# A change to a kernel

A Trainium2 kernel in raw Bass for eight cores. Each change is traced through the code before it is run; then its result is given, and at the end why.

## The inputs

From the reference program:

~~~python
kernel_name = 'mk_adj_preln_d1_adj_r2_b5b278'
_drawn_inputs = setup_inputs
def setup_inputs(seed: int=0):
    np.random.seed(seed)
    _w = jnp.asarray
    def _rec_inputs():
        import jax
        import jax.numpy as jnp
        _gk = jax.random.key(seed)
        x = -0.0001538 + 1 * jax.random.normal(jax.random.fold_in(_gk, 1), (8, 1024, 384), jnp.float32)
        _a = jax.random.bernoulli(jax.random.fold_in(_gk, 2), 0.00195312, (8, 1024, 1024))
        _af = _a.astype(jnp.float32)
        _af = _af * jax.random.uniform(jax.random.fold_in(_gk, 3), (8, 1024, 1024), jnp.float32, 0.05, 0.999992)
        adj = _af
        return (x, adj)
    x, adj = _rec_inputs()
    def _L0_gnn_setup():
        import jax, jax.numpy as jnp
        import numpy as np
        B, N, D, H = (8, 512, 384, 12)
        HD = D // H
        def _split_heads(x):
            b, n, _ = x.shape
            return x.reshape(b, n, H, HD).transpose(0, 2, 1, 3)
        key = jax.random.key(seed)
        ks = jax.random.split(key, 10)
        input_graph = jax.random.normal(ks[0], (B, N, D), dtype=jnp.float32)
        u = jax.random.uniform(ks[1], (B, N, N), dtype=jnp.float32)
        keep = jax.random.uniform(ks[2], (B, N, N)) < 0.15
        adj = jnp.where(keep, u, 0.0)
        s = 1.0 / np.sqrt(D)
        Wq = jax.random.normal(ks[3], (D, D), dtype=jnp.float32) * s
        bq = jnp.zeros((D,), dtype=jnp.float32)
        Wk = jax.random.normal(ks[4], (D, D), dtype=jnp.float32) * s
        bk = jnp.zeros((D,), dtype=jnp.float32)
        Wv = jax.random.normal(ks[5], (D, D), dtype=jnp.float32) * s
        bv = jnp.zeros((D,), dtype=jnp.float32)
        beta = jnp.asarray(0.1, dtype=jnp.float32)
        return {'input_graph': input_graph, 'adj': adj, 'Wq': Wq, 'bq': bq, 'Wk': Wk, 'bk': bk, 'Wv': Wv, 'bv': bv, 'beta': beta}
    _L0_gnn_all = _L0_gnn_setup()
    _L0_gnn_in = {k: v for k, v in _L0_gnn_all.items() if k in ('Wq', 'bq', 'Wk', 'bk', 'Wv', 'bv', 'beta')}
    del _L0_gnn_all
    return {'x': x, 'adj': adj, 'L0_gnn_Wq': _L0_gnn_in['Wq'], 'L0_gnn_bq': _L0_gnn_in['bq'], 'L0_gnn_Wk': _L0_gnn_in['Wk'], 'L0_gnn_bk': _L0_gnn_in['bk'], 'L0_gnn_Wv': _L0_gnn_in['Wv'], 'L0_gnn_bv': _L0_gnn_in['bv'], 'L0_gnn_beta': _L0_gnn_in['beta']}
def setup_inputs(seed=0):
    import zlib
    import numpy as np
    out = dict(_drawn_inputs(seed))
    spreads = {'L0_gnn_bq': (0.0, 0.776), 'L0_gnn_bk': (0.0, 0.8), 'L0_gnn_bv': (0.0, 0.1)}
    factors = {}
    for name, (base, spread) in spreads.items():
        noise = np.random.default_rng([zlib.crc32(name.encode()), seed]).standard_normal(out[name].shape)
        drawn = base * np.exp(spread * noise) if base else spread * noise
        out[name] = jnp.asarray(drawn.astype(out[name].dtype))
    for name, factor in factors.items():
        out[name] = (out[name] * factor).astype(out[name].dtype)
    return out
~~~

## The kernel

This version passes the check below.

~~~python
import math
from contextlib import ExitStack
import concourse.bass as bass
from concourse import mybir
B, N, D, H = 8, 1024, 384, 12
HD = D // H
P = 128
NT = N // P
KC = D // P
GH = P // HD
NG = H // GH
CW = 512
NHALF = N // CW
TPH = CW // P
EPS = 1e-5
SCALE = 1.0 / math.sqrt(HD)
MASKED = 9.0e15
BIG = 3.0e38
TERMS = ((0, 0), (1, 0), (0, 1))
SK = len(TERMS) * HD
PAIR = 2
PAIRS = NT // PAIR
S_SLOTS = 2
P_SLOTS = 4
T_SLOTS = 2 * GH
UNITS = H * NT
PAIR_UNITS = PAIR * H
GROUP_UNITS = PAIR * GH
GROUPS = UNITS // GROUP_UNITS
BLOCKS = 2 * KC * NHALF
K_BLOCKS = KC * NHALF
LAST_UNITS = UNITS - GROUP_UNITS
ROUND = 4
ROUNDS = UNITS // ROUND
WEIGH_FROM = 3
BLOCKED = GROUPS - 2
BATCHES = ((0, NG), (NG, 2 * NG), (2 * NG, 3 * NG), (3 * NG, BLOCKED))
RELAYED = 16 * GH * GH
T_BANKS = 3
K0, K1, Q0, Q1 = range(4)
BLOCK_ORDER = ((K0, 0), (Q0, 0), (K0, 1), (Q0, 1), (K1, 0), (K1, 1), (K0, 2), (K1, 2), (Q0, 2),
               (Q1, 0), (Q1, 1), (Q1, 2))
FIRST_OF_HALF1 = BLOCK_ORDER.index((K1, 0))
TURN_DURING = BLOCK_ORDER.index((Q0, 1))
LOW_LAST = (0, 2, 1)
FIRST_TILES = 2
W_PIECES = ((0, 1), (1, KC))
ADD_FROM = (0, 0, 0, 1, 1, len(BATCHES))
LATE_V = 2
EARLY_BLOCKS = BLOCKS - KC
STD_TILES = ((0, 2), (2, TPH), (TPH, NT))
WARM_UP = 12
WARM_AFTER = (0, 7)
X_TILES = ((0, 1), (1, 2), (2, 3), (3, TPH), (TPH, 6), (6, NT))
DMA = 16
STACKED = DMA * len(TERMS)
DVE_MASKS = 2
def piece(c):
    return 0 if c == 0 else 1
def unit(u):
    pair, r = divmod(u, PAIR_UNITS)
    h, s = divmod(r, PAIR)
    if u >= LAST_UNITS:
        s, j = divmod(u - LAST_UNITS, GH)
        h = H - GH + j
    return PAIR * pair + s, h, s
def turned_to(u):
    t, h, s = unit(u)
    return (t // PAIR * H + h) % T_SLOTS, s
def visit(q):
    w = q - WEIGH_FROM
    return divmod(w, 2) if 0 <= w < 2 * (GROUPS - 1) else None
def finished(q):
    n, half = divmod(q - WEIGH_FROM, 2)
    return n if half == 1 and 0 <= n < GROUPS - 1 else None
def turned_order():
    order = []
    def turn(u, half):
        if 0 <= u < UNITS:
            order.append((u, half))
    for q in range(ROUNDS):
        u = ROUND * q
        turn(u - 3, 0)
        turn(u - 3, 1)
        turn(u - 2, 0)
        turn(u - 1, 0)
        turn(u - 2, 1)
        turn(u - 1, 1)
        turn(u, 0)
        turn(u, 1)
    for u in range(UNITS - 3, UNITS):
        turn(u, 0)
        turn(u, 1)
    banks, last, here = {}, {}, {}
    for i, turned in enumerate(order):
        b = i % T_BANKS
        banks[turned], last[turned] = b, here.get(b)
        here[b] = turned
    return banks, last
T_BANK, T_BEFORE = turned_order()
def gnn_layer_kernel(nc, x, adj, Wq, bq, Wk, bk, Wv, bv, beta, out):
    fp32, f32r = mybir.dt.float32, mybir.dt.float32r
    ALU, ACT = mybir.AluOpType, mybir.ActivationFunctionType
    x_t = x.rearrange("(t p) d -> p t d", p=P)
    ctx = ExitStack()
    with ctx:
        def sb(name, shape, where=ctx):
            return where.enter_context(nc.sbuf_tensor(name, shape, fp32))
        def bank(name, banks=1):
            return ctx.enter_context(nc.psum_tensor(name, [P, banks, CW], fp32))
        def sem(name):
            return ctx.enter_context(nc.semaphore(name))
        ident = sb("ident", [P, P])
        b_k, nbq = (sb(n, [P, KC]) for n in ("b_k", "nbq"))
        b_rows = sb("b_rows", [2 * KC, P])
        b_v = sb("b_v", [P, D])
        nbeta = sb("nbeta", [P, 1])
        stats = sb("stats", [P, NT, 6])
        mv = sb("mv", [P, NT, 2])
        veps, rstd, expo = (sb(n, [P, NT]) for n in ("veps", "rstd", "expo"))
        v = sb("v", [P, NT, D])
        adj_t = sb("adj_t", [P, N])
        mask = [sb(f"mask{i}", [P, N]) for i in range(2 * PAIR)]
        adj_early = mask[DVE_MASKS:2 * DVE_MASKS]
        nmax = [sb(f"nmax{i}", [P, PAIR, H]) for i in range(2)]
        rsum = [sb(f"rsum{i}", [P, GH, NG, PAIR]) for i in range(2)]
        rinv = sb("rinv", [P, GH, NG, PAIR])
        r_block = sb("r_block", [P, GH, NG, PAIR])
        oT = [sb(f"oT{i}", [P, PAIR, P]) for i in range(2)]
        o_sb = sb("o_sb", [P, NG, PAIR * P])
        x_res = sb("x_res", [P, NG, PAIR * GH, HD])
        x_last = x_res[:, BLOCKED % NG:].rearrange("p s b d -> p s (b d)")
        xb = sb("xb", [P, NT, D])
        ks = sb("ks", [SK, H, N])
        with ExitStack() as early:
            w_raw = [sb(f"w_raw{i}", [P, KC, D], early) for i in range(3)]
        qs = sb("qs", [SK, H, CW])
        with ExitStack() as early:
            wk = sb("wk", [P, 2, KC, D], early)
            k_stage = [sb("k_stage0", [P, 2, N], early)]
            hT0 = sb("hT0", [P, 2, KC, TPH, P], early)
            wv = sb("wv", [P, 2, KC, D], early)
            k_stage += [sb("k_stage1", [P, 2, N], early)]
            sb("unused", [P, CW], early)
            hT1 = sb("hT1", [P, 2, KC, TPH, P], early)
            wq = sb("wq", [P, 2, KC, D], early)
            k_stage += [sb("k_stage2", [P, 2, N], early)]
        q_stage = xb[:].rearrange("p t d -> p (t d)").rearrange("p (c s n) -> p c s n", s=2, c=KC)
        with ExitStack() as units:
            prob = [sb(f"prob{i}", [P, N], units) for i in range(P_SLOTS)]
            pT = [sb(f"pT{i}", [P, NT, PAIR, P], units) for i in range(T_SLOTS)]
        pT = pT[:4] + pT[-1:] + pT[4:-1]
        def stage(s, c, part):
            return k_stage[c][:, part, CW * s:CW * (s + 1)] if s < Q0 else q_stage[:, c, part]
        def h_half(part, i, half):
            return (hT0, hT1)[half][:, part, i]
        def h_tile(part, t):
            return (hT0, hT1)[t // TPH][:, part, :, t % TPH]
        ps_s = bank("ps_s", 2 * S_SLOTS)
        ps_t = [bank(f"ps_t{i}") for i in range(T_BANKS)]
        ps_o = bank("ps_o")
        ps_h = (*ps_t, ps_o)
        ps_v = (ps_o, ps_t[2])
        def kq_bank(m):
            return ps_s[:, m % 4] if m < EARLY_BLOCKS else ps_o[:, 0]
        x_ld = [sem(f"x_ld{i}") for i in range(len(X_TILES))]
        wk_ld, wq_ld = ([sem(f"{n}_ld{i}") for i in range(len(W_PIECES))] for n in ("wk", "wq"))
        wv_ld = sem("wv_ld")
        b_ld, bv_ld, beta_ld = sem("b_ld"), sem("bv_ld"), sem("beta_ld")
        b_mm, b_moved = sem("b_mm"), sem("b_moved")
        c_set = sem("c_set")
        c_neg = sem("c_neg")
        bn_done = sem("bn_done")
        mv_done = sem("mv_done")
        ve_done = sem("ve_done")
        rstd_done = sem("rstd_done")
        xn_done = sem("xn_done")
        ht_mm = sem("ht_mm")
        h_hi, h_lo = sem("h_hi"), sem("h_lo")
        wk_hi, wk_lo, wk_last_lo = sem("wk_hi"), sem("wk_lo"), sem("wk_last_lo")
        wq_hi, wq_lo = sem("wq_hi"), sem("wq_lo")
        wv_hi, wv_lo = sem("wv_hi"), sem("wv_lo")
        kq_mm = sem("kq_mm")
        kq_hi, kq_lo = sem("kq_hi"), sem("kq_lo")
        late_full, late_hi, late_lo = sem("late_full"), sem("late_hi"), sem("late_lo")
        st_k = [[sem(f"st_k{c}{j}") for j in range(GH)] for c in range(KC)]
        st_q0 = [[sem(f"st_q0{c}{j}") for j in range(GH)] for c in range(KC)]
        st_q1 = [sem(f"st_q1{j}") for j in range(GH)]
        v_mm, v_ev = sem("v_mm"), sem("v_ev")
        v_copied, v_biased = sem("v_copied"), sem("v_biased")
        adj_early_ld, adj_ld = sem("adj_early_ld"), sem("adj_ld")
        m_set = sem("m_set")
        m_part = sem("m_part")
        m_done = sem("m_done")
        qk_done = sem("qk_done")
        max_done = sem("max_done")
        exp_done = sem("exp_done")
        t_done = [sem(f"t_done{i}") for i in range(2)]
        pt_moved = [sem(f"pt_moved{i}") for i in range(2)]
        pv_done = sem("pv_done")
        ri_done = sem("ri_done")
        r_ld = sem("r_ld")
        o_done, o_scaled = sem("o_done"), sem("o_scaled")
        o_moved, ot_done, o_divided = sem("o_moved"), sem("ot_done"), sem("o_divided")
        x_added = sem("x_added")
        res_done = sem("res_done")
        last_pv_done, last_o_moved = sem("last_pv_done"), sem("last_o_moved")
        last_ot_done, last_ri_done = sem("last_ot_done"), sem("last_ri_done")
        last_res_done = sem("last_res_done")
        xr_ld, xl_ld = sem("xr_ld"), sem("xl_ld")
        out_st = sem("out_st")
        block = ctx.enter_context(nc.Block())
        def stack_q0(queue, c, j):
            for g, (_, b) in enumerate(TERMS):
                queue.dma_start(qs[HD * g:HD * (g + 1), GH * c + j, :],
                                stage(Q0, c, b)[HD * j:HD * (j + 1)]).then_inc(st_q0[c][j], DMA)
        @block.sync
        def _(sp):
            def load_x(i):
                tiles = slice(*X_TILES[i])
                sp.dma_start(xb[:, tiles, :], x_t[:, tiles, :]).then_inc(x_ld[i], DMA)
            def load_w(i, src, ld, n):
                cols = slice(P * W_PIECES[n][0], P * W_PIECES[n][1])
                sp.dma_start(w_raw[i][:, :, cols], src.rearrange("(c p) n -> p c n", p=P)[:, :, cols]).then_inc(ld, DMA)
            for i in range(4):
                load_x(i)
            load_w(0, Wk, wk_ld[0], 0)
            load_w(1, Wq, wq_ld[0], 0)
            for i, src in enumerate((bk, bq)):
                sp.dma_start(b_rows[KC * i:KC * (i + 1), :], src.rearrange("(c p) -> c p", p=P)).then_inc(b_ld, DMA)
            load_x(4)
            load_x(5)
            load_w(0, Wk, wk_ld[1], 1)
            load_w(1, Wq, wq_ld[1], 1)
            sp.dma_start(w_raw[2][:], Wv.rearrange("(c p) n -> p c n", p=P)).then_inc(wv_ld, DMA)
            sp.dma_start(nbeta[:], beta.rearrange("(o n) -> o n", o=1).to_broadcast([P, 1])).then_inc(beta_ld, DMA)
            for t in range(DVE_MASKS):
                sp.dma_start(adj_early[t][:], adj[P * t:P * (t + 1), :]).then_inc(adj_early_ld, DMA)
            sp.dma_start(b_v[:], bv.rearrange("(o n) -> o n", o=1).to_broadcast([P, D])).then_inc(bv_ld, DMA)
            def stack_k(c, j):
                for g, (a, _) in enumerate(TERMS):
                    sp.dma_start(ks[HD * g:HD * (g + 1), GH * c + j, :],
                                 k_stage[c][HD * j:HD * (j + 1), a]).then_inc(st_k[c][j], DMA)
            for c in range(KC):
                sp.wait_ge(kq_lo, BLOCK_ORDER.index((K1, c)) + 1)
                for j in range(GH):
                    stack_k(c, j)
            sp.wait_ge(kq_lo, BLOCK_ORDER.index((Q0, KC - 1)) + 1)
            for j in range(GH):
                stack_q0(sp, KC - 1, j)
            def stack_q1(j):
                for g, (_, b) in enumerate(TERMS):
                    sp.dma_start(qs[HD * g:HD * (g + 1), j::GH, :],
                                 q_stage[HD * j:HD * (j + 1), :, b]).then_inc(st_q1[j], DMA)
            def rows(a, pair):
                return a[PAIR * P * pair:PAIR * P * (pair + 1), :]
            def by_block(a, n, j):
                pair, g = divmod(n, NG)
                return rows(a, pair).rearrange("(b r) (g j d) -> g j r b d", r=HD, j=GH, d=HD)[g, j]
            def last_cols(a, first, count):
                cols = slice(first, first + count)
                return rows(a, PAIRS - 1).rearrange("(s p) d -> p s d", p=P)[:, :, cols]
            def load_x_res(i):
                if i > 0:
                    sp.wait_ge(out_st, DMA * GH * BATCHES[i - 1][1])
                for n in range(*BATCHES[i]):
                    for j in range(GH):
                        sp.dma_start(x_res[HD * j:HD * (j + 1), n % NG], by_block(x, n, j)).then_inc(xr_ld, DMA)
            def relay_sums(i):
                here = slice(0, BATCHES[i][1] - BATCHES[i][0])
                sp.wait_ge(ri_done, i + 1)
                if i > 0:
                    sp.wait_ge(o_scaled, BATCHES[i - 1][1])
                for j in range(GH):
                    for b in range(GH):
                        sp.dma_start(r_block[HD * j:HD * (j + 1), b, here],
                                     rinv[HD * b:HD * (b + 1), j, here]).then_inc(r_ld, DMA)
            def store(i):
                sp.wait_ge(res_done, i + 1)
                for n in range(*BATCHES[i]):
                    for j in range(GH):
                        sp.dma_start(by_block(out, n, j), x_res[HD * j:HD * (j + 1), n % NG]).then_inc(out_st, DMA)
            for i in range(len(BATCHES)):
                load_x_res(i)
                if i == PAIRS - 1:
                    sp.dma_start(x_last, last_cols(x, D - 2 * P, 2 * P)).then_inc(xl_ld, DMA)
                if i == 1:
                    for j in range(GH):
                        sp.wait_ge(qk_done, PAIR_UNITS + PAIR * (H - GH + j + 1))
                        if j == 0:
                            sp.wait_ge(late_lo, KC)
                        stack_q1(j)
                relay_sums(i)
                store(i)
            sp.wait_ge(x_added, 1)
            sp.dma_start(last_cols(out, D - 2 * P, P), x_last[:, :, 0:P]).then_inc(out_st, DMA)
            for s in range(PAIR):
                sp.wait_ge(last_res_done, GH * (s + 1))
                sp.dma_start(last_cols(out, D - P, P)[:, s], x_last[:, s, P:2 * P]).then_inc(out_st, DMA)
            sp.wait_ge(out_st, DMA * (GH * BLOCKED + 1 + PAIR))
        @block.gpsimd
        def _(pool):
            nc.gpsimd.memset(ident[:], 0.0).then_inc(c_set, 1)
            nc.gpsimd.memset(expo[:], -0.5).then_inc(c_set, 1)
            pool.wait_ge(c_set, 2)
            nc.gpsimd.affine_select(out=ident[:], in_=ident[:], compare_op=ALU.not_equal, fill=1.0, base=0,
                                    pattern=[[-1, P]], channel_multiplier=1).then_inc(c_set, 1)
            def load_adj(t):
                pool.dma_start(adj_t[:], adj[P * t:P * (t + 1), :]).then_inc(adj_ld, DMA)
            def invert_std(i):
                part = slice(*STD_TILES[i])
                pool.wait_ge(ve_done, i + 1)
                nc.gpsimd.tensor_tensor(rstd[:, part], veps[:, part], expo[:, part], ALU.pow).then_inc(rstd_done, 1)
            invert_std(0)
            invert_std(1)
            invert_std(2)
            pool.wait_ge(wk_hi, len(W_PIECES))
            pool.wait_ge(xn_done, NT)
            cols = slice(P * (KC - 1), P * KC)
            nc.gpsimd.tensor_tensor(wk[:, 1, :, cols].bitcast(f32r), w_raw[0][:, :, cols], wk[:, 0, :, cols],
                                    ALU.subtract).then_inc(wk_last_lo, 1)
            load_adj(DVE_MASKS)
            for c in range(KC - 1):
                pool.wait_ge(kq_lo, BLOCK_ORDER.index((Q0, c)) + 1)
                if c == 0:
                    pool.wait_ge(wk_lo, KC - 1)
                    pool.wait_ge(wk_last_lo, 1)
                    pool.wait_ge(wq_lo, KC)
                else:
                    pool.wait_ge(wv_lo, 1)
                for j in range(GH):
                    stack_q0(pool, c, j)
            def add_x(i):
                first, stop = BATCHES[i]
                pool.wait_ge(r_ld, RELAYED * (i + 1))
                for n in range(first, stop):
                    o = o_sb[:, n % NG].rearrange("p (s b d) -> p s b d", s=PAIR, d=HD)
                    pool.wait_ge(o_done, n + 1)
                    nc.gpsimd.tensor_tensor(o, o, r_block[:, :, n % NG].rearrange("p b s -> p s b").unsqueeze(3).to_broadcast([P, PAIR, GH, HD]),
                                            ALU.mult).then_inc(o_scaled, 1)
                pool.wait_ge(o_scaled, stop)
                pool.wait_ge(xr_ld, DMA * GH * stop)
                cols = x_res[:, 0:stop - first].rearrange("p g b d -> p g (b d)")
                nc.gpsimd.tensor_tensor(cols, o_sb[:, 0:stop - first], cols, ALU.add).then_inc(res_done, 1)
            def add_last_x():
                pool.wait_ge(o_divided, 1)
                pool.wait_ge(xl_ld, DMA)
                cols = x_last[:, :, 0:P]
                nc.gpsimd.tensor_tensor(cols, o_sb[:, BLOCKED % NG].rearrange("p (s n) -> p s n", s=PAIR), cols, ALU.add).then_inc(x_added, 1)
            def finish_late():
                pool.wait_ge(bv_ld, DMA)
                for t in range(NT - LATE_V, NT):
                    pool.wait_ge(v_copied, t - (NT - LATE_V) + 1)
                    nc.gpsimd.tensor_tensor(v[:, t, :], v[:, t, :], b_v[:], ALU.add).then_inc(v_biased, 1)
                for m in range(EARLY_BLOCKS, BLOCKS):
                    s, c = BLOCK_ORDER[m]
                    high, low = stage(s, c, 0), stage(s, c, 1)
                    pool.wait_ge(late_full, m - EARLY_BLOCKS + 1)
                    nc.gpsimd.tensor_copy(high.bitcast(f32r), low).then_inc(late_hi, 1)
                    pool.wait_ge(late_hi, m - EARLY_BLOCKS + 1)
                    nc.gpsimd.tensor_tensor(low.bitcast(f32r), low, high, ALU.subtract).then_inc(late_lo, 1)
            pool.wait_ge(m_done, DVE_MASKS)
            for t in range(DVE_MASKS, NT):
                m = mask[t % (2 * PAIR)]
                pool.wait_ge(adj_ld, DMA * (t - DVE_MASKS + 1))
                if t >= 2 * PAIR:
                    pool.wait_ge(max_done, PAIR_UNITS * (t // PAIR - 1))
                nc.gpsimd.tensor_scalar(m[:], adj_t[:], 0.0, MASKED, ALU.is_le, ALU.mult).then_inc(m_part, 1)
                nc.gpsimd.tensor_scalar(adj_t[:], adj_t[:], nbeta[:, 0:1], None, ALU.mult).then_inc(m_part, 1)
                pool.wait_ge(m_part, 2 * (t - DVE_MASKS) + 2)
                nc.gpsimd.tensor_tensor(m[:], m[:], adj_t[:], ALU.add).then_inc(m_done, 1)
                if t + 1 < NT:
                    pool.wait_ge(m_done, t + 1)
                    load_adj(t + 1)
                if t == DVE_MASKS:
                    finish_late()
                if t + 1 >= 2 * PAIR:
                    for i in range(ADD_FROM[t + 1 - 2 * PAIR], ADD_FROM[t + 2 - 2 * PAIR]):
                        add_x(i)
            add_last_x()
        @block.scalar
        def _(act):
            def split_wk(n):
                cols = slice(P * W_PIECES[n][0], P * W_PIECES[n][1])
                act.wait_ge(wk_ld[n], DMA)
                nc.scalar.copy(wk[:, 0, :, cols].bitcast(f32r), w_raw[0][:, :, cols]).then_inc(wk_hi, 1)
            def split_wq(n):
                cols = slice(P * W_PIECES[n][0], P * W_PIECES[n][1])
                act.wait_ge(wq_ld[n], DMA)
                nc.scalar.activation(wq[:, 0, :, cols].bitcast(f32r), w_raw[1][:, :, cols], ACT.Copy,
                                     scale=-SCALE).then_inc(wq_hi, 1)
            def split_h(t):
                act.wait_ge(ht_mm, t + 1)
                nc.scalar.activation(h_tile(0, t).bitcast(f32r),
                                     ps_h[t % 4][:, 0, 0:D].rearrange("p (c n) -> p c n", c=KC),
                                     ACT.Relu).then_inc(h_hi, 1)
            def stage_high(m):
                s, c = BLOCK_ORDER[m]
                act.wait_ge(kq_mm, m + 1)
                if m == 0:
                    act.wait_ge(b_moved, 2)
                nc.scalar.activation(stage(s, c, 0).bitcast(f32r), kq_bank(m), ACT.Identity,
                                     bias=(b_k if s < Q0 else nbq)[:, c:c + 1]).then_inc(kq_hi, 1)
            split_h(0)
            split_h(1)
            split_wk(0)
            split_h(2)
            split_h(3)
            split_wq(0)
            stage_high(0)
            split_wk(1)
            stage_high(1)
            split_wq(1)
            stage_high(2)
            for t in range(TPH, NT):
                split_h(t)
            act.wait_ge(wv_ld, DMA)
            nc.scalar.copy(wv[:, 0].bitcast(f32r), w_raw[2][:]).then_inc(wv_hi, 1)
            for m in range(3, EARLY_BLOCKS):
                stage_high(m)
            def copy_v(t):
                act.wait_ge(v_mm, t + 1)
                nc.scalar.copy(v[:, t, :], ps_v[t % 2][:, 0, 0:D]).then_inc(v_copied, 1)
            def stage_full(m):
                s, c = BLOCK_ORDER[m]
                act.wait_ge(kq_mm, m + 1)
                for j in range(GH):
                    act.wait_ge(st_q0[c][j], STACKED)
                nc.scalar.activation(stage(s, c, 1), kq_bank(m), ACT.Identity,
                                     bias=nbq[:, c:c + 1]).then_inc(late_full, 1)
            def exponentials(u):
                t, h, s = unit(u)
                pair = t // PAIR
                act.wait_ge(max_done, u + 1)
                if u % PAIR_UNITS == 0 and pair >= 2:
                    act.wait_ge(ri_done, pair - 1)
                p = prob[u % P_SLOTS]
                nc.scalar.activation(p[:], p[:], ACT.Exp, bias=nmax[pair % 2][:, s, h:h + 1], scale=-1.0,
                                     accum_out=rsum[pair % 2][:, h % GH, h // GH, s:s + 1]).then_inc(exp_done, 1)
            def move_pt(u, half):
                act.wait_ge(t_done[half], u + 1)
                if u >= 2 * GROUP_UNITS:
                    act.wait_ge(pv_done, u // GROUP_UNITS - 1)
                if u in (4, 8):
                    for j in range(GH):
                        act.wait_ge(st_k[u // 4][j], STACKED)
                slot, s = turned_to(u)
                nc.scalar.copy(pT[slot][:, TPH * half:TPH * (half + 1), s],
                               ps_t[T_BANK[u, half]][:, 0].rearrange("p (k n) -> p k n", k=TPH)).then_inc(pt_moved[half], 1)
            def move_last_o(s):
                act.wait_ge(last_pv_done, s + 1)
                nc.scalar.copy(oT[1][:, s], ps_s[:, s, 0:P]).then_inc(last_o_moved, 1)
            def move(u):
                if u >= 0:
                    move_pt(u, 1)
            for q in range(ROUNDS):
                u = ROUND * q
                exponentials(u)
                if q == 0:
                    copy_v(NT - LATE_V)
                exponentials(u + 1)
                if q == 0:
                    copy_v(NT - 1)
                if q < WEIGH_FROM:
                    stage_full(EARLY_BLOCKS + q)
                move(u - 2)
                move(u - 1)
                move(u)
                exponentials(u + 2)
                move(u + 1)
                exponentials(u + 3)
            move(UNITS - 2)
            move(UNITS - 1)
            move_last_o(0)
            move_last_o(1)
        @block.vector
        def _(dve):
            def statistics(t):
                for i, (first, _) in enumerate(X_TILES):
                    if t == first:
                        dve.wait_ge(x_ld[i], DMA)
                nc.vector.bn_stats(stats[:, t, :], xb[:, t, :]).then_inc(bn_done, 1)
            def moments(i):
                tiles, part = range(*STD_TILES[i]), slice(*STD_TILES[i])
                for t in tiles:
                    dve.wait_ge(bn_done, t + 1)
                    nc.vector.bn_aggr(mv[:, t, :], stats[:, t, :]).then_inc(mv_done, 1)
                dve.wait_ge(mv_done, part.stop)
                nc.vector.tensor_scalar(veps[:, part], mv[:, part, 1], EPS, None, ALU.add).then_inc(ve_done, 1)
            def normalise(t):
                for i, (first, _) in enumerate(STD_TILES):
                    if t == first:
                        dve.wait_ge(rstd_done, i + 1)
                nc.vector.tensor_scalar(xb[:, t, :], xb[:, t, :], mv[:, t, 0:1], rstd[:, t:t + 1],
                                        ALU.subtract, ALU.mult).then_inc(xn_done, 1)
            def split_h(t):
                dve.wait_ge(h_hi, t + 1)
                nc.vector.scalar_tensor_tensor(h_tile(1, t).bitcast(f32r),
                                               ps_h[t % 4][:, 0, 0:D].rearrange("p (c n) -> p c n", c=KC), 0.0,
                                               h_tile(0, t), ALU.max, ALU.subtract).then_inc(h_lo, 1)
            def stage_low(m):
                s, c = BLOCK_ORDER[m]
                dve.wait_ge(kq_hi, m + 1)
                nc.vector.scalar_tensor_tensor(stage(s, c, 1).bitcast(f32r), kq_bank(m),
                                               (b_k if s < Q0 else nbq)[:, c:c + 1], stage(s, c, 0),
                                               ALU.add, ALU.subtract).then_inc(kq_lo, 1)
            def split_wk(c):
                cols = slice(P * c, P * (c + 1))
                dve.wait_ge(wk_hi, piece(c) + 1)
                nc.vector.tensor_tensor(wk[:, 1, :, cols].bitcast(f32r), w_raw[0][:, :, cols], wk[:, 0, :, cols],
                                        ALU.subtract).then_inc(wk_lo, 1)
            def split_wq(c):
                cols = slice(P * c, P * (c + 1))
                dve.wait_ge(wq_hi, piece(c) + 1)
                nc.vector.scalar_tensor_tensor(wq[:, 1, :, cols].bitcast(f32r), w_raw[1][:, :, cols], -SCALE,
                                               wq[:, 0, :, cols], ALU.mult, ALU.subtract).then_inc(wq_lo, 1)
            def move_v(t):
                dve.wait_ge(v_mm, t + 1)
                nc.vector.tensor_tensor(v[:, t, :], ps_v[t % 2][:, 0, 0:D], b_v[:], ALU.add).then_inc(v_ev, 1)
            def make_mask(t):
                if t == 0:
                    dve.wait_ge(adj_early_ld, DMA * DVE_MASKS)
                nc.vector.tensor_scalar(mask[t][:], adj_early[t][:], 0.0, MASKED, ALU.is_le, ALU.mult).then_inc(m_set, 1)
                dve.wait_ge(m_set, t + 1)
                nc.vector.scalar_tensor_tensor(mask[t][:], adj_early[t][:], nbeta[:, 0:1], mask[t][:],
                                               ALU.mult, ALU.add).then_inc(m_done, 1)
            for i in range(2):
                for t in range(*STD_TILES[i]):
                    statistics(t)
                moments(i)
                if i == 0:
                    normalise(0)
                    normalise(1)
            split_h(0)
            split_h(1)
            normalise(2)
            normalise(3)
            split_wk(0)
            split_h(2)
            split_h(3)
            dve.wait_ge(b_mm, 1)
            nc.vector.tensor_copy(b_k[:], ps_s[:, 3, 0:KC]).then_inc(b_moved, 1)
            nc.vector.tensor_scalar(nbq[:], ps_s[:, 3, KC:2 * KC], -SCALE, None, ALU.mult).then_inc(b_moved, 1)
            statistics(4)
            statistics(5)
            split_wq(0)
            statistics(6)
            statistics(7)
            moments(2)
            split_wk(1)
            for t in range(TPH, NT):
                normalise(t)
            split_wq(1)
            stage_low(0)
            for t in range(TPH, NT):
                split_h(t)
            stage_low(1)
            stage_low(2)
            stage_low(3)
            split_wq(2)
            stage_low(4)
            dve.wait_ge(wv_hi, 1)
            nc.vector.tensor_tensor(wv[:, 1].bitcast(f32r), w_raw[2][:], wv[:, 0], ALU.subtract).then_inc(wv_lo, 1)
            dve.wait_ge(beta_ld, DMA)
            nc.vector.tensor_scalar(nbeta[:], nbeta[:], -1.0, None, ALU.mult).then_inc(c_neg, 1)
            dve.wait_ge(c_neg, 1)
            for m in range(5, EARLY_BLOCKS):
                if m - 5 < DVE_MASKS:
                    make_mask(m - 5)
                stage_low(m)
            dve.wait_ge(bv_ld, DMA)
            for t in range(NT - LATE_V):
                move_v(t)
            def masked_max(u):
                t, h, s = unit(u)
                dve.wait_ge(qk_done, u + 1)
                if u >= P_SLOTS:
                    dve.wait_ge(t_done[1], u - P_SLOTS + 1)
                if h == 0:
                    dve.wait_ge(m_done, t + 1)
                b = 2 * (u % S_SLOTS)
                nc.vector.tensor_tensor_reduce(
                    out=prob[u % P_SLOTS][:], in0=ps_s[:, b:b + 2, :],
                    in1=mask[t % (2 * PAIR)][:].rearrange("p (a n) -> p a n", a=2), scale=1.0, scalar=BIG,
                    op0=ALU.add, op1=ALU.min, accum_out=nmax[t // PAIR % 2][:, s, h:h + 1]).then_inc(max_done, 1)
            def move_pt(u, half):
                dve.wait_ge(t_done[half], u + 1)
                if u >= 2 * GROUP_UNITS:
                    dve.wait_ge(pv_done, u // GROUP_UNITS - 1)
                if u in (4, 8):
                    for j in range(GH):
                        dve.wait_ge(st_k[u // 4][j], STACKED)
                slot, s = turned_to(u)
                nc.vector.tensor_copy(pT[slot][:, TPH * half:TPH * (half + 1), s],
                                      ps_t[T_BANK[u, half]][:, 0].rearrange("p (k n) -> p k n", k=TPH)).then_inc(pt_moved[half], 1)
            def invert_sums(i):
                first, stop = BATCHES[i]
                here = slice(0, stop - first)
                dve.wait_ge(exp_done, GROUP_UNITS * stop)
                if i > 0:
                    dve.wait_ge(r_ld, RELAYED * i)
                nc.vector.reciprocal(rinv[:, :, here], rsum[first // NG % 2][:, :, here]).then_inc(ri_done, 1)
            def turn_blocks(n):
                dve.wait_ge(pv_done, n + 1)
                if n >= NG:
                    dve.wait_ge(res_done, n // NG)
                nc.vector.transpose(o_sb[:, n % NG], ps_o[:, 0, 0:PAIR * P]).then_inc(o_done, 1)
            def move_o():
                dve.wait_ge(pv_done, GROUPS - 1)
                nc.vector.tensor_copy(oT[0][:], ps_o[:, 0, 0:PAIR * P].rearrange("p (s n) -> p s n", s=PAIR)).then_inc(o_moved, 1)
            def invert_last_sums(g):
                dve.wait_ge(exp_done, UNITS)
                nc.vector.reciprocal(rinv[:, :, g:NG], rsum[(PAIRS - 1) % 2][:, :, g:NG]).then_inc(last_ri_done, 1)
            def divide():
                g = BLOCKED % NG
                dve.wait_ge(last_ri_done, 1)
                dve.wait_ge(ot_done, 1)
                dve.wait_ge(res_done, PAIRS - 1)
                nc.vector.tensor_tensor(o_sb[:, g].rearrange("p (s h d) -> p s h d", s=PAIR, d=HD),
                                        ps_o[:, 0, PAIR * P:].rearrange("p (s h d) -> p s h d", s=PAIR, d=HD),
                                        rinv[:, :, g].rearrange("p h s -> p s h").unsqueeze(3).to_broadcast([P, PAIR, GH, HD]),
                                        ALU.mult).then_inc(o_divided, 1)
            def divide_last(s):
                dve.wait_ge(last_ri_done, 1)
                dve.wait_ge(last_ot_done, s + 1)
                if s == 0:
                    dve.wait_ge(xl_ld, DMA)
                for j in range(GH):
                    cols = x_last[:, s, P + HD * j:P + HD * (j + 1)]
                    nc.vector.scalar_tensor_tensor(cols, ps_s[:, 2 + s, HD * j:HD * (j + 1)], rinv[:, j, NG - 1, s:s + 1], cols,
                                                   ALU.mult, ALU.add).then_inc(last_res_done, 1)
            def move(u):
                if u >= 0:
                    move_pt(u, 0)
            for q in range(ROUNDS):
                u = ROUND * q
                masked_max(u)
                masked_max(u + 1)
                move(u - 2)
                move(u - 1)
                masked_max(u + 2)
                move(u)
                masked_max(u + 3)
                move(u + 1)
                n = finished(q)
                if n is not None:
                    turn_blocks(n)
                for i, (_, stop) in enumerate(BATCHES):
                    if finished(q + 1) == stop - 1:
                        invert_sums(i)
            move_o()
            move(UNITS - 2)
            move(UNITS - 1)
            invert_last_sums(BLOCKED % NG)
            divide()
            for s in range(PAIR):
                divide_last(s)
        @block.tensor
        def _(pe):
            pe.wait_ge(c_set, 3)
            def warm(times):
                for _ in range(times):
                    nc.tensor.matmul(ps_s[:, 1, 0:P], ident[:], ident[:], start=True, stop=True)
            def turn_h(t):
                pe.wait_ge(xn_done, t + 1)
                if t >= 4:
                    pe.wait_ge(h_lo, t - 3)
                for c in range(KC):
                    last = nc.tensor.transpose(ps_h[t % 4][:, 0, P * c:P * (c + 1)],
                                               xb[:, t, P * c:P * (c + 1)], ident[:])
                last.then_inc(ht_mm, 1)
            def order_of_terms(m):
                return LOW_LAST if m < FIRST_OF_HALF1 else tuple(range(len(TERMS)))
            def project_kq(m, n):
                s, c = BLOCK_ORDER[m]
                half, w = s % 2, (wk if s < Q0 else wq)
                a, b = TERMS[n]
                terms = order_of_terms(m)
                if n == 0:
                    if m == EARLY_BLOCKS:
                        pe.wait_ge(v_copied, 1)
                    elif m > EARLY_BLOCKS:
                        pe.wait_ge(late_full, m - EARLY_BLOCKS)
                    elif m >= 4:
                        pe.wait_ge(kq_lo, m - 3)
                    if m == 3:
                        pe.wait_ge(b_moved, 2)
                if m == FIRST_OF_HALF1:
                    pe.wait_ge(h_lo if b else h_hi, NT)
                if s == K0 and c == KC - 1 and a:
                    pe.wait_ge(wk_last_lo, 1)
                elif s == K0:
                    pe.wait_ge(wk_lo if a else wk_hi, c + 1 if a else piece(c) + 1)
                if s == Q0:
                    pe.wait_ge(wq_lo if a else wq_hi, c + 1 if a else piece(c) + 1)
                for i in range(KC):
                    last = nc.tensor.matmul(kq_bank(m), w[:, a, i, P * c:P * (c + 1)].bitcast(f32r),
                                            h_half(b, i, half).bitcast(f32r),
                                            start=(n == i == 0), stop=(n == terms[-1] and i == KC - 1))
                if n == terms[-1]:
                    last.then_inc(kq_mm, 1)
            def project_first(n, tiles):
                a, b = TERMS[n]
                pe.wait_ge(wk_lo if a else wk_hi, 1)
                pe.wait_ge(h_lo if b else h_hi, tiles.stop)
                for i in range(KC):
                    last = nc.tensor.matmul(ps_s[:, 0, P * tiles.start:P * tiles.stop], wk[:, a, i, 0:P].bitcast(f32r),
                                            hT0[:, b, i, tiles.start:tiles.stop].bitcast(f32r),
                                            start=(n == i == 0), stop=(n == LOW_LAST[-1] and i == KC - 1))
                if n == LOW_LAST[-1] and tiles.stop == TPH:
                    last.then_inc(kq_mm, 1)
            def turn_biases():
                pe.wait_ge(b_ld, 2 * DMA)
                nc.tensor.transpose(ps_s[:, 3, 0:2 * KC], b_rows[:], ident[0:2 * KC, 0:2 * KC]).then_inc(b_mm, 1)
            def project_v(t):
                if t == 0:
                    pe.wait_ge(wv_lo, 1)
                if t >= 2:
                    pe.wait_ge(v_ev, t - 1)
                for n, (a, b) in enumerate(TERMS):
                    for i in range(KC):
                        last = nc.tensor.matmul(ps_v[t % 2][:, 0, 0:D], h_tile(a, t)[:, i].bitcast(f32r),
                                                wv[:, b, i].bitcast(f32r),
                                                start=(n == i == 0), stop=(n == len(TERMS) - 1 and i == KC - 1))
                last.then_inc(v_mm, 1)
            def scores(u):
                t, h, s = unit(u)
                if u == 0:
                    for j in range(GH):
                        pe.wait_ge(st_k[0][j], STACKED)
                if t == 0:
                    pe.wait_ge(st_k[h // GH][h % GH], STACKED)
                    pe.wait_ge(st_q0[h // GH][h % GH], STACKED)
                if t == TPH and h < GH:
                    pe.wait_ge(st_q1[h], STACKED)
                if u == 0:
                    pe.wait_ge(kq_lo, EARLY_BLOCKS)
                if u >= S_SLOTS:
                    pe.wait_ge(max_done, u - S_SLOTS + 1)
                for k in range(NHALF):
                    last = nc.tensor.matmul(ps_s[:, 2 * (u % S_SLOTS) + k],
                                            qs[:, h, P * (t % TPH):P * (t % TPH + 1)].bitcast(f32r),
                                            ks[:, h, CW * k:CW * (k + 1)].bitcast(f32r), start=True, stop=True)
                last.then_inc(qk_done, 1)
            def wait_bank(turned):
                last = T_BEFORE[turned]
                if last is None:
                    if T_BANK[turned] == 2:
                        pe.wait_ge(v_copied, LATE_V)
                else:
                    pe.wait_ge(pt_moved[last[1]], last[0] + 1)
            def turn_probs(u, half):
                if half == 0:
                    pe.wait_ge(exp_done, u + 1)
                wait_bank((u, half))
                for k in range(TPH):
                    cols = slice(CW * half + P * k, CW * half + P * (k + 1))
                    last = nc.tensor.transpose(ps_t[T_BANK[u, half]][:, 0, P * k:P * (k + 1)], prob[u % P_SLOTS][:, cols], ident[:])
                last.then_inc(t_done[half], 1)
            def weigh_values(n, half):
                g = n % NG
                pe.wait_ge(pt_moved[half], GROUP_UNITS * (n + 1))
                if half == 0:
                    if n >= 1:
                        pe.wait_ge(o_done, n)
                    else:
                        pe.wait_ge(late_full, KC)
                        pe.wait_ge(v_ev, NT - LATE_V)
                        pe.wait_ge(v_biased, LATE_V)
                for k in range(TPH * half, TPH * (half + 1)):
                    for j in range(GH):
                        h = GH * g + j
                        last = nc.tensor.matmul(ps_o[HD * j:HD * (j + 1), 0, 0:PAIR * P], v[:, k, HD * h:HD * (h + 1)],
                                                pT[(GH * n + j) % T_SLOTS][:, k], start=(k == 0), stop=(k == NT - 1))
                if half == 1:
                    last.then_inc(pv_done, 1)
            def weigh_last_values(s):
                pe.wait_ge(max_done, UNITS - 1)
                for k in range(NT):
                    if k % TPH == 0:
                        pe.wait_ge(pt_moved[k // TPH], LAST_UNITS + GH * (s + 1))
                    for j in range(GH):
                        h = H - GH + j
                        last = nc.tensor.matmul(ps_s[HD * j:HD * (j + 1), s, 0:P], v[:, k, HD * h:HD * (h + 1)],
                                                pT[turned_to(LAST_UNITS + j)[0]][:, k, s], start=(k == 0), stop=(k == NT - 1))
                last.then_inc(last_pv_done, 1)
            def turn_last_output(s):
                pe.wait_ge(last_o_moved, s + 1)
                pe.wait_ge(max_done, UNITS)
                nc.tensor.transpose(ps_s[:, 2 + s, 0:P], oT[1][:, s], ident[:]).then_inc(last_ot_done, 1)
            def turn_output():
                pe.wait_ge(o_moved, 1)
                for s in range(PAIR):
                    last = nc.tensor.transpose(ps_o[:, 0, P * (PAIR + s):P * (PAIR + s + 1)], oT[0][:, s], ident[:])
                last.then_inc(ot_done, 1)
            warm(WARM_UP)
            for t in range(FIRST_TILES):
                turn_h(t)
                warm(WARM_AFTER[t])
            for n in LOW_LAST[:-1]:
                project_first(n, slice(0, FIRST_TILES))
            for t in range(FIRST_TILES, TPH):
                turn_h(t)
            turn_biases()
            project_first(LOW_LAST[-1], slice(0, FIRST_TILES))
            for n in LOW_LAST:
                project_first(n, slice(FIRST_TILES, TPH))
            for m in range(1, EARLY_BLOCKS):
                for i, n in enumerate(order_of_terms(m)):
                    project_kq(m, n)
                    if m == TURN_DURING and i < 2:
                        for t in (TPH + 2 * i, TPH + 2 * i + 1):
                            turn_h(t)
            for t in range(NT - LATE_V - 1):
                project_v(t)
            scores(0)
            project_v(NT - LATE_V - 1)
            scores(1)
            project_v(NT - LATE_V)
            def turn(u, half):
                if u >= 0:
                    turn_probs(u, half)
            for q in range(ROUNDS):
                u = ROUND * q
                if q > 0:
                    scores(u)
                turn(u - 3, 0)
                turn(u - 3, 1)
                if q > 0:
                    scores(u + 1)
                else:
                    scores(2)
                    project_v(NT - 1)
                    scores(3)
                if q < WEIGH_FROM:
                    for n in range(len(TERMS)):
                        project_kq(EARLY_BLOCKS + q, n)
                else:
                    weigh_values(*visit(q))
                turn(u - 2, 0)
                turn(u - 1, 0)
                turn(u - 2, 1)
                if q > 0:
                    scores(u + 2)
                turn(u - 1, 1)
                turn(u, 0)
                if q > 0:
                    scores(u + 3)
                turn(u, 1)
            turn(UNITS - 3, 0)
            turn(UNITS - 3, 1)
            weigh_values(GROUPS - 2, 1)
            turn(UNITS - 2, 0)
            turn(UNITS - 2, 1)
            turn_output()
            turn(UNITS - 1, 0)
            turn(UNITS - 1, 1)
            weigh_last_values(0)
            weigh_last_values(1)
            turn_last_output(0)
            turn_last_output(1)
BATCHED = ("x", "adj")
SHARED = ("L0_gnn_Wq", "L0_gnn_bq", "L0_gnn_Wk", "L0_gnn_bk", "L0_gnn_Wv", "L0_gnn_bv", "L0_gnn_beta")
def kernel(**inputs):
    import numpy as np
    import concourse.bacc as bacc
    from concourse.bass_utils import run_bass_kernel_spmd
    nc = bacc.Bacc("TRN2", target_bir_lowering=False, num_devices=1)
    maps, args = [{} for _ in range(B)], []
    for name in BATCHED + SHARED:
        a = np.ascontiguousarray(inputs[name]).reshape(np.shape(inputs[name]) or (1,))
        for core in range(B):
            maps[core][f"in_{name}"] = a[core] if name in BATCHED else a
        one = maps[0][f"in_{name}"]
        args.append(nc.dram_tensor(f"in_{name}", one.shape, mybir.dt.from_np(one.dtype), kind="ExternalInput").ap())
    args.append(nc.dram_tensor("out", (N, D), mybir.dt.float32, kind="ExternalOutput").ap())
    gnn_layer_kernel(nc, *args)
    r = run_bass_kernel_spmd(nc, maps, core_ids=list(range(B)))
    return np.stack([r.results[core]["out"] for core in range(B)])
~~~

## The check

Each version is built for the chip and then run in the instruction-level simulator with its race detector on. The run must end, and the outputs must be finite and agree with the reference within bounds. A version can fail by a data race, a semaphore race, a deadlock, NaN or inf, wrong values, a read of memory that it has not written, or a refusal by the build. The simulator fills memory that was never written with NaN and refuses most reads of bytes that still belong to an earlier tile. The race detector takes semaphore waits and drains, with what follows from them, as order. Queue order serves between TensorE's matmuls and transposes, except in the row-tile case below; on another engine it does not order a compute instruction's write after an earlier compute instruction's read, whatever the distance. It also counts as data races, when nothing orders them, two engines on one PSUM bank and 32-partition quadrant, reads included; two matmuls from different row tiles of one tiling mode into one bank and quadrant; and two Pool instructions in which different Q7 cores both read or both write the same 16 partitions, the cores being counted from each operand's start partition. A wait on an engine's compute instruction covers its earlier compute instructions. Most reads of SBUF or PSUM bytes last written under another tensor's name are refused, padding included.

## Change 1, to the kernel above

~~~diff
--- before.py
+++ after.py
@@ -161,6 +161,8 @@
         ps_o = bank("ps_o")
         ps_h = (*ps_t, ps_o)
         ps_v = (ps_o, ps_t[2])
+        def weighed(n):
+            return ps_o[:, 0, PAIR * P * (n % 2):PAIR * P * (n % 2 + 1)]
         def kq_bank(m):
             return ps_s[:, m % 4] if m < EARLY_BLOCKS else ps_o[:, 0]
         x_ld = [sem(f"x_ld{i}") for i in range(len(X_TILES))]
@@ -281,15 +283,15 @@
                     for j in range(GH):
                         sp.dma_start(by_block(out, n, j), x_res[HD * j:HD * (j + 1), n % NG]).then_inc(out_st, DMA)
             for i in range(len(BATCHES)):
-                load_x_res(i)
-                if i == PAIRS - 1:
-                    sp.dma_start(x_last, last_cols(x, D - 2 * P, 2 * P)).then_inc(xl_ld, DMA)
                 if i == 1:
                     for j in range(GH):
                         sp.wait_ge(qk_done, PAIR_UNITS + PAIR * (H - GH + j + 1))
                         if j == 0:
                             sp.wait_ge(late_lo, KC)
                         stack_q1(j)
+                load_x_res(i)
+                if i == PAIRS - 1:
+                    sp.dma_start(x_last, last_cols(x, D - 2 * P, 2 * P)).then_inc(xl_ld, DMA)
                 relay_sums(i)
                 store(i)
             sp.wait_ge(x_added, 1)
@@ -604,10 +606,10 @@
                 dve.wait_ge(pv_done, n + 1)
                 if n >= NG:
                     dve.wait_ge(res_done, n // NG)
-                nc.vector.transpose(o_sb[:, n % NG], ps_o[:, 0, 0:PAIR * P]).then_inc(o_done, 1)
+                nc.vector.transpose(o_sb[:, n % NG], weighed(n)).then_inc(o_done, 1)
             def move_o():
                 dve.wait_ge(pv_done, GROUPS - 1)
-                nc.vector.tensor_copy(oT[0][:], ps_o[:, 0, 0:PAIR * P].rearrange("p (s n) -> p s n", s=PAIR)).then_inc(o_moved, 1)
+                nc.vector.tensor_copy(oT[0][:], weighed(GROUPS - 2).rearrange("p (s n) -> p s n", s=PAIR)).then_inc(o_moved, 1)
             def invert_last_sums(g):
                 dve.wait_ge(exp_done, UNITS)
                 nc.vector.reciprocal(rinv[:, :, g:NG], rsum[(PAIRS - 1) % 2][:, :, g:NG]).then_inc(last_ri_done, 1)
@@ -617,7 +619,7 @@
                 dve.wait_ge(ot_done, 1)
                 dve.wait_ge(res_done, PAIRS - 1)
                 nc.vector.tensor_tensor(o_sb[:, g].rearrange("p (s h d) -> p s h d", s=PAIR, d=HD),
-                                        ps_o[:, 0, PAIR * P:].rearrange("p (s h d) -> p s h d", s=PAIR, d=HD),
+                                        weighed(GROUPS - 1).rearrange("p (s h d) -> p s h d", s=PAIR, d=HD),
                                         rinv[:, :, g].rearrange("p h s -> p s h").unsqueeze(3).to_broadcast([P, PAIR, GH, HD]),
                                         ALU.mult).then_inc(o_divided, 1)
             def divide_last(s):
@@ -641,10 +643,10 @@
                 masked_max(u + 2)
                 move(u)
                 masked_max(u + 3)
-                move(u + 1)
                 n = finished(q)
                 if n is not None:
                     turn_blocks(n)
+                move(u + 1)
                 for i, (_, stop) in enumerate(BATCHES):
                     if finished(q + 1) == stop - 1:
                         invert_sums(i)
@@ -761,16 +763,16 @@
                 g = n % NG
                 pe.wait_ge(pt_moved[half], GROUP_UNITS * (n + 1))
                 if half == 0:
-                    if n >= 1:
-                        pe.wait_ge(o_done, n)
-                    else:
+                    if n >= 2:
+                        pe.wait_ge(o_done, n - 1)
+                    elif n == 0:
                         pe.wait_ge(late_full, KC)
                         pe.wait_ge(v_ev, NT - LATE_V)
                         pe.wait_ge(v_biased, LATE_V)
                 for k in range(TPH * half, TPH * (half + 1)):
                     for j in range(GH):
                         h = GH * g + j
-                        last = nc.tensor.matmul(ps_o[HD * j:HD * (j + 1), 0, 0:PAIR * P], v[:, k, HD * h:HD * (h + 1)],
+                        last = nc.tensor.matmul(weighed(n)[HD * j:HD * (j + 1), :], v[:, k, HD * h:HD * (h + 1)],
                                                 pT[(GH * n + j) % T_SLOTS][:, k], start=(k == 0), stop=(k == NT - 1))
                 if half == 1:
                     last.then_inc(pv_done, 1)
@@ -791,7 +793,7 @@
             def turn_output():
                 pe.wait_ge(o_moved, 1)
                 for s in range(PAIR):
-                    last = nc.tensor.transpose(ps_o[:, 0, P * (PAIR + s):P * (PAIR + s + 1)], oT[0][:, s], ident[:])
+                    last = nc.tensor.transpose(weighed(GROUPS - 1)[:, P * s:P * (s + 1)], oT[0][:, s], ident[:])
                 last.then_inc(ot_done, 1)
             warm(WARM_UP)
             for t in range(FIRST_TILES):
~~~

### Trace

1. Hunks in diff order.
   - `weighed(n)`: a new view of `ps_o[:, 0, ...]`, columns 0:256 for even n and 256:512 for odd n. `ps_o` is `bank("ps_o")`, a single bank.
   - SP: for `i == 1` the `qk_done`/`late_lo` waits and `stack_q1` now come before `load_x_res(1)`. Touches `qs`, `st_q1`, `x_res`, `xr_ld`, `out_st`.
   - `turn_blocks`, `move_o`, `divide`: the PSUM read becomes `weighed(...)`.
   - DVE round: `turn_blocks(n)` moves ahead of `move(u + 1)`.
   - `weigh_values`: the wait becomes `o_done >= n - 1` for n >= 2, none for n = 1, the old three waits for n = 0. The output becomes `weighed(n)`.
   - `turn_output`: the destination becomes `weighed(GROUPS - 1)`.

2. Constants. UNITS = 12 * 8 = 96, GROUP_UNITS = 8, GROUPS = 12, ROUNDS = 24. `weigh_values(n, 0)` runs in PE round 2n+3 and `weigh_values(n, 1)` in round 2n+4. `finished(q)` returns n at DVE round q = 2n+4, where u = 8n+16.
   Shapes: `weighed(n)` is [128, 256] fp32, 1 KiB per partition, so both halves fill one 2 KiB bank. The slice `[HD * j:HD * (j + 1), :]` is 32 partitions by 256 columns, matching the moving operand `pT[..][:, k]` of 2 * 128 columns. Shapes and alignment are legal.

3. SP hunk: can the new order stall? Before `i == 1`, `store(0)` has waited for `res_done >= 1`. `stack_q1(j)` then waits for `qk_done` 42, 44, 46, 48.
   Score 47 is issued in PE round 11 and needs `max_done >= 46`. DVE round 10 holds `turn_blocks(3)`, which waits for `res_done >= 1`, already met by batch 0. The Pool's `add_x(0)` comes after mask 5 and needs only `o_done >= 3`, the relayed sums and `xr_ld` of batch 0. No load of batch 1 is needed for score 47.
   Score 48 (t = 4) waits for `st_q1[0]`, now issued sooner. The overwrite of `qs` is still guarded: `qk_done` 24 + 2 * (9 + j) covers heads j, 4+j, 8+j of pair 1. `load_x_res(1)` keeps its `out_st` wait. This hunk closes.

4. DVE reorder: can `turn_blocks(n)` before `move(u + 1)` deadlock? It waits for `pv_done >= n + 1`, posted by `weigh_values(n, 1)` in PE round 2n+4. `masked_max(u + 3)`, already ahead of it on DVE, needs `scores(u + 3)`, issued later in that same PE round. So the matmuls with `pv_done` are already ahead in the PE queue.
   For n >= 3 it also waits for `res_done >= n // NG`, whose chain needs `turn_blocks` of earlier groups only. `turn_blocks(6)`, at u = 64, waits for `add_x(1)`; that follows mask 7, which needs `max_done >= 48`, already reached. No cycle.

5. Accumulation bits. `start=(k == 0)` clears the bits over the whole bank in the quadrant, beyond the 256 columns, by the Trainium skill's PSUM page. Could group n+1 clear group n while it is open? Group n ends at k = 7 in round 2n+4, and group n+1 starts in round 2n+5 on the same queue. Only bits are cleared, not data, so the finished half keeps its values. Closed by PE order.

6. The main question: `turn_blocks(n)` reads one half of `ps_o` on DVE while `weigh_values(n + 1, 0)` writes the other half on PE. Bytes are disjoint, yet it is one bank, and the four j slices touch all four quadrants. The Trainium skill's PSUM page says any two engines on one bank and quadrant at once collide, even at disjoint columns. Is there an order?
   The old line `pe.wait_ge(o_done, n)` gave it: group 1 waited for `o_done >= 1`. Now group 1 has no `o_done` wait, and group 2 waits for `o_done >= 1`, which covers `turn_blocks(0)` but not `turn_blocks(1)`.

7. Could another wait cover the transpose? Take n = 0. DVE round 4 (u = 16), in order: `masked_max(16)`, `masked_max(17)`, `move(14)`, `move(15)`, `masked_max(18)`, `move(16)`, `masked_max(19)`, `turn_blocks(0)`, `move(17)`. Covering the transpose requires a wait on `move(17)` or something later on DVE, or on `o_done`.
   PE round 5 (u = 20) up to `weigh_values(1, 0)`:
   - `scores(20)`: `max_done >= 19`, that is `masked_max(18)`.
   - `turn(17, 0)`: `exp_done >= 18`; its bank's previous user, three places back in the order, is (15, 1), so `pt_moved[1] >= 16`, from ACT.
   - `turn(17, 1)`: the previous user is (16, 0), so `pt_moved[0] >= 17`, that is `move(16)`.
   - `scores(21)`: `max_done >= 20`, that is `masked_max(19)`.
   - `weigh_values(1, 0)`: `pt_moved[0] >= 16`, that is `move(15)`.
   The furthest DVE point reached is `masked_max(19)`, the instruction immediately before `turn_blocks(0)`. `move(17)` is not waited for.

8. Indirect routes. ACT's `exponentials(17)` needs `max_done >= 18`, and its `ri_done` wait applies only from pair 2. ACT's `move_pt` waits on PE's `t_done` and `pv_done`. Readers of `o_done` besides PE are in the Pool's `add_x`, whose `res_done` reaches DVE and SP, not PE before this point. None orders `turn_blocks(0)` ahead of the matmuls.
   In the opposite direction, the transpose waits for `pv_done >= 1` from PE round 4, which says nothing about the later round 5 matmuls. The pair is unordered both ways.

9. A middle trip, n = 4: `turn_blocks(4)` is in DVE round 12 (u = 48) after `masked_max(51)`. PE round 13 reaches `max_done >= 52`, again `masked_max(51)`, then `weigh_values(5, 0)` waits for `o_done >= 4`, which is `turn_blocks(3)`. The same gap.
   The last, n = 9: `weigh_values(10, 0)` in PE round 23 waits for `o_done >= 9`, which is `turn_blocks(8)`; `turn_blocks(9)` in DVE round 22 stays uncovered.

10. Tail. `move_o` reads `weighed(10)`, columns 0:256, after `pv_done >= 11`. `turn_output` waits for `o_moved` and writes `weighed(11)`, columns 256:512, and `divide` reads those after `ot_done`. `turn_blocks(9)` also precedes `move_o` on DVE, so `o_moved` covers it. The tail is ordered.

11. Weighing. Splitting the bank removes byte overlap but not bank sharing, and the relaxed `o_done` wait leaves the DVE transpose of group n and the PE matmuls of group n+1 unordered in all four quadrants, first at group 1. Deadlock, values and legality raise nothing earlier. The forecast is a data race, a PSUM bank conflict on `ps_o`.

Verdict before the run: it fails with a data race (chance of passing: 4 in 100).

### Result

The version failed with a data race.

~~~text
PsumBankConflict: PSUM bank conflict (core 0): PE WRITE(ps_o) and the earlier DVE READ(ps_o) both use PSUM bank 7, partitions 0-31, and nothing orders them: the earlier instruction is DVE instruction #121 and engine PE is only synchronized with DVE instructions through #120.
Prior Instruction I-1223 : DVE StreamTranspose wait:S[pv_done]>=1 out=[dt.float32@o_sb_set:[[768, 128], [1, 256]]] in=[dt.float32@ps_o_set:[[512, 128], [1, 256]]]  update:S[o_done]++1
Current Instruction I-2372 :  PE Matmult wait:S[pt_moved0]>=16 out=[dt.float32@ps_o_set+256:[[512, 32], [1, 256]]] in=[dt.float32@pT7_set:[[2048, 128], [1, 256]], dt.float32@v_set+128:[[3072, 128], [1, 32]]] start_tensor_calc=True stop_tensor_calc=False tile_size=(128, 32) tile_position=(0, 0) 
~~~

## Why change 1 failed

Another version passed the same check. Against the failing version:

~~~diff
--- before.py
+++ after.py
@@ -162,7 +162,7 @@
         ps_h = (*ps_t, ps_o)
         ps_v = (ps_o, ps_t[2])
         def weighed(n):
-            return ps_o[:, 0, PAIR * P * (n % 2):PAIR * P * (n % 2 + 1)]
+            return ps_o[:, 0, PAIR * P * (n // (GROUPS - 1)):PAIR * P * (n // (GROUPS - 1) + 1)]
         def kq_bank(m):
             return ps_s[:, m % 4] if m < EARLY_BLOCKS else ps_o[:, 0]
         x_ld = [sem(f"x_ld{i}") for i in range(len(X_TILES))]
@@ -638,14 +638,14 @@
                 u = ROUND * q
                 masked_max(u)
                 masked_max(u + 1)
+                n = finished(q)
+                if n is not None:
+                    turn_blocks(n)
                 move(u - 2)
                 move(u - 1)
                 masked_max(u + 2)
                 move(u)
                 masked_max(u + 3)
-                n = finished(q)
-                if n is not None:
-                    turn_blocks(n)
                 move(u + 1)
                 for i, (_, stop) in enumerate(BATCHES):
                     if finished(q + 1) == stop - 1:
@@ -763,9 +763,9 @@
                 g = n % NG
                 pe.wait_ge(pt_moved[half], GROUP_UNITS * (n + 1))
                 if half == 0:
-                    if n >= 2:
-                        pe.wait_ge(o_done, n - 1)
-                    elif n == 0:
+                    if n >= 1:
+                        pe.wait_ge(o_done, n)
+                    else:
                         pe.wait_ge(late_full, KC)
                         pe.wait_ge(v_ev, NT - LATE_V)
                         pe.wait_ge(v_biased, LATE_V)
~~~

The message names a DVE `StreamTranspose` that increments `o_done` and a PE `Matmult` that waits for `pt_moved0` at 16. These are `turn_blocks(0)` and the first matmul of `weigh_values(1, 0)`. Columns 0:256 are read and columns 256:512 written, but both lie in PSUM bank 7, partitions 0-31.

The failing version gives group 1 no `o_done` wait and later groups only `pe.wait_ge(o_done, n - 1)`. PE's other waits stop one instruction short: `scores(21)` needs `max_done >= 20`, which is `masked_max(19)`, directly ahead of the transpose. That fits "only synchronized with DVE instructions through #120" against #121. In the kernel before the change, `pe.wait_ge(o_done, n)` protected the pair.

Hunk 3 restores that wait for every n >= 1 and cures the race. Hunk 2 moves `turn_blocks(n)` ahead of `masked_max(u + 2)`, so the `max_done` wait in `scores(u + 4)` would cover it as well; neither hunk was run alone.

The rule comes from the Trainium skill's PSUM page, and the check agrees: two engines must not be on one bank and quadrant at once, even at disjoint columns. That page measures the collision as an error with mostly wrong data for the reader, so on a chip the results would mostly be wrong whenever the two overlap in time (not run).

The trace in hindsight. The forecast was right. No trace step that the verdict rests on is false. Step 2's round 2n+4, repeated in step 5, does not hold for n = 10: `weigh_values(10, 1)` runs after the last round, 23, which changes nothing in the argument. Step 7 decided it: it set out DVE round 4 with `turn_blocks(0)` right after `masked_max(19)` and showed that PE round 5 reaches no further than that instruction, which is the #120 against #121 of the message. The result settles steps 6 to 8 for group 0 against group 1. The later pairs in step 9 follow from the same code but appear in no message. The pass of the other version supports step 3, since the moved `stack_q1` stays there.

To carry over. When one PSUM bank is split into halves so that TensorE can fill one while VectorE reads the other, check the order by bank and quadrant, and count which VectorE instruction TensorE's remaining waits actually reach.
